# A change to a kernel

A Trainium2 kernel in raw Bass. Each change is traced through the code before it is run; then its result is given, and at the end why.

## The inputs

From the reference program:

~~~python
kernel_name = 'mk_sandwich_d2_jaxref_r8_0720e9'
~~~

The reference program's inputs, by name, type and shape:

~~~text
L0_attn_h: float32 [2, 512, 256]
L0_attn_wq: float32 [2048, 256]
L0_attn_bq: float32 [2048]
L0_attn_wk: float32 [2048, 256]
L0_attn_bk: float32 [2048]
L0_attn_wv: float32 [2048, 256]
L0_attn_bv: float32 [2048]
L0_attn_wo: float32 [256, 2048]
L0_attn_bo: float32 [256]
L0_attn_ln_g: float32 [256]
L0_attn_ln_b: float32 [256]
L0_ffn_gate_W_packed: int32 [2048, 128]
L0_ffn_gate_scales: float32 [2048, 8]
L0_ffn_up_W_packed: int32 [2048, 128]
L0_ffn_up_scales: float32 [2048, 8]
L0_ffn_down_W_packed: int32 [256, 1024]
L0_ffn_down_scales: float32 [256, 64]
L1_attn_W_qkv: float32 [768, 256]
L1_attn_W_out: float32 [256, 256]
L1_ffn_lut: float32 [16]
L1_ffn_gate_idx: int32 [688, 256]
L1_ffn_up_idx: int32 [688, 256]
L1_ffn_down_idx: int32 [256, 688]
~~~

## The kernel

This version passes the check below. Parts that the changes do not touch are left out, as marked.

~~~python
from contextlib import ExitStack
import concourse.bass as bass
from concourse import mybir
ALU = mybir.AluOpType
ACT = mybir.ActivationFunctionType
AX_X = mybir.AxisListType.X
F32 = mybir.dt.float32
F16 = mybir.dt.float16
BF16 = mybir.dt.bfloat16
FP8 = mybir.dt.float8e4
I32 = mybir.dt.int32
P = 128
B, S, D = 2, 512, 256
TPB = S // P
KC = D // P
HEADS, DK = 16, 128
HD = HEADS * DK
LN_EPS = 1e-5
MASKED = -1e30
X_SCALE = 16.0
W_SCALE = 256.0
STAGES = 4
P_SCALE = 64.0
UNITS = B * HEADS
W_COLS = 1024
W_PIECES = 4 * 4096 // W_COLS + 2
MLP = 2048
M_TILES = MLP // P
NIBBLES = 2
Q_BLOCK = 32
Q_ROWS = Q_BLOCK // NIBBLES
Q_COLS = 512
Q_PIECES = 3 * MLP // Q_COLS
FP4_AS_FP8 = 64.0
DW = 1024
FT = D // P
ATT_SCALE = 16.0
CUM_EPS = 1e-9
OUT1_SCALE = (D // 16) ** -0.5
INTER = 688
I_TILES = -(-INTER // P)
LUT = 16
GU_COLS = KC * 2 * INTER
DOWN_COLS = I_TILES * D
GU_PIECES = 4
L_PIECES = GU_PIECES + 2
def sandwich(nc, x_in, wqT, wkT, wvT, woT, bqT, bkT, bvT, bo, gT, bT, ropes, w1T, packed, scales, codes, lut, out):
    with ExitStack() as ctx:
        def sb(name, shape, dt):
            return ctx.enter_context(nc.sbuf_tensor(name, shape, dt))
        def sem(name):
            return ctx.enter_context(nc.semaphore(name))
        bank = [ctx.enter_context(nc.psum_tensor(f"bank{i}", [P, 512], F32)) for i in range(8)]
        acc_bank, S_bank, T_bank, proj_bank, o_bank = bank[0:2], bank[2:4], bank[4:6], bank[6], bank[7]
# ... lines 55 to 60 left out
        std = sb("std", [P, TPB], F32)
        rstd = sb("rstd", [P, TPB], F32)
        eps_ln = sb("eps_ln", [P, 1], F32)
        xTh = sb("xTh", [P, KC, B * S], F16)
        xTl = sb("xTl", [P, KC, B * S], F16)
        identf = sb("identf", [P, P], F32)
        identb = sb("identb", [P, P], BF16)
        maskb = sb("maskb", [P, P], BF16)
        zerob = sb("zerob", [P, 512], BF16)
        stage = sb("stage", [P, 2, 1024], F32)
        wh = [sb(f"w{n}h", [P, 4096], F16) for n in "qkvo"]
        wl = [sb(f"w{n}l", [P, 4096], F16) for n in "qkvo"]
        bias_q = sb("bias_q", [P, HEADS], F32)
        bias_k = sb("bias_k", [P, HEADS], F32)
        bias_v = sb("bias_v", [P, HEADS], F32)
        bo_row = sb("bo_row", [P, D], F32)
        ln_g = sb("ln_g", [P, KC], F32)
        ln_b = sb("ln_b", [P, KC], F32)
        rope = sb("rope", [P, 4, S], F32)
# ... lines 80 to 84 left out
        lut_row = sb("lut_row", [P, LUT], F32)
        w2dh = sb("w2dh", [P, DOWN_COLS], F16)
        w2dl = sb("w2dl", [P, DOWN_COLS], F16)
        qf = sb("qf", [P, 2, S], F32)
        xT = qf
        rc = sb("rc", [P, 2, S], F32)
        rs = sb("rs", [P, 2, S], F32)
        rr = sb("rr", [P, 2, S], F32)
        qkh = sb("qkh", [P, 2, 2, S], F16)
        qkl = sb("qkl", [P, 2, 2, S], F16)
        vh = sb("vh", [P, 2, S], F16)
        vl = sb("vl", [P, 2, S], F16)
        prob = sb("prob", [P, 2, TPB, S], F32)
        nmax = sb("nmax", [P, 2, TPB], F32)
        psum_row = sb("psum_row", [P, 2, TPB], F32)
        rinv = sb("rinv", [P, 2, TPB], F32)
        pTh = sb("pTh", [P, TPB, S], F16)
        pTl = sb("pTl", [P, TPB, S], F16)
        oh = sb("oh", [P, S], F16)
        ol = sb("ol", [P, S], F16)
        gel = qf
        inter = rc
        ih = [qkh[:, i, 0, :] for i in range(2)]
        il = [qkl[:, i, 0, :] for i in range(2)]
        G_bank, U_bank = S_bank, T_bank
        idx = [rope[:, 2 * i:2 * i + 2, :].rearrange("p f s -> p (f s)").bitcast(I32) for i in range(2)]
# ... lines 111 to 122 left out
        att = prob[:, 1, 1, :]
        ones = prob[:, 1, 2, :]
        atth = [pTh[:, i, :] for i in range(FT)]
        attl = [pTl[:, i, :] for i in range(FT)]
        fh = [w[:, :].rearrange("p (c n) -> p c n", c=NIBBLES) for w in wh[0:3]]
        fl = [w[:, :].rearrange("p (c n) -> p c n", c=NIBBLES) for w in wl[0:3]]
        qkv_bank = [[bank[2], bank[3], bank[4]], [bank[5], bank[6], bank[7]]]
        s_x = [sem("s_x0"), sem("s_x1")]
        s_small = sem("s_small")
        s_w = [sem("s_w0"), sem("s_w1")]
        s_out = sem("s_out")
        s_raw = [sem("s_raw0"), sem("s_raw1")]
        s_idx = [sem("s_idx0"), sem("s_idx1")]
        s_lut = sem("s_lut")
        d_bits = sem("d_bits")
        d_w32 = sem("d_w32")
        a_fh = sem("a_fh")
        d_fl = sem("d_fl")
        d_hot = sem("d_hot")
# ... lines 142 to 171 left out
        d_nrm = sem("d_nrm")
        d_vec = sem("d_vec")
        g_res = sem("g_res")
        t_xT = sem("t_xT")
        d_xT = sem("d_xT")
        a_xTh = sem("a_xTh")
        d_xTl = sem("d_xTl")
        a_wh = sem("a_wh")
        d_wl = sem("d_wl")
        t_proj = sem("t_proj")
        t_S = sem("t_S")
        t_T = sem("t_T")
        t_pv = sem("t_pv")
        t_op = sem("t_op")
        a_qk = sem("a_qk")
        a_exp = sem("a_exp")
        a_Th = sem("a_Th")
        a_qkh = sem("a_qkh")
        a_vh = sem("a_vh")
        a_oh = sem("a_oh")
# ... lines 192 to 194 left out
        d_vl = sem("d_vl")
        d_rinv = sem("d_rinv")
        d_ol = sem("d_ol")
# ... lines 198 to 208 left out
        def w_piece(j):
            return j * W_COLS // 4096, j * W_COLS % 4096
        def w_high(j):
            w, c0 = w_piece(j)
            return wh[w][:, c0:c0 + W_COLS] if w < 4 else w1h[:, c0 // DW, :]
        def w_low(j):
            w, c0 = w_piece(j)
            return wl[w][:, c0:c0 + W_COLS] if w < 4 else w1l[:, c0 // DW, :]
        def q_piece(j):
            c0 = j * Q_COLS % MLP
            return j * Q_COLS // MLP, slice(c0, c0 + Q_COLS)
        def l_piece(j):
            if j < GU_PIECES:
                n = GU_COLS // GU_PIECES
                return j * n, n, wh[3][:, j * n:(j + 1) * n], wl[3][:, j * n:(j + 1) * n]
            n = DOWN_COLS // (L_PIECES - GU_PIECES)
            c = (j - GU_PIECES) * n
            return GU_COLS + c, n, w2dh[:, c:c + n], w2dl[:, c:c + n]
        def i_rows(m):
            return min(P, INTER - m * P)
        def first(n):
            return isinstance(n, int) and n == 0
        block = ctx.enter_context(nc.Block())
        def pipeline(eng, step, finish_batch):
            def unit(n):
                return (n // HEADS, n % HEADS, n, n % 2) if 0 <= n < UNITS else None
            def around(n):
                return unit(n), unit(n + 1), unit(n - 1), unit(n - 2)
# ... lines 237 to 251 left out
        def _(sp):
            for b in range(B):
                sp.dma_start(x[:, b * TPB:(b + 1) * TPB, :], x_tok[:, b * TPB:(b + 1) * TPB, :]).then_inc(s_x[b], 16)
            for dst, src in ((bias_q, bqT), (bias_k, bkT), (bias_v, bvT), (ln_g, gT), (ln_b, bT)):
                sp.dma_start(dst[:, :], src).then_inc(s_small, 16)
            sp.dma_start(bo_row[:, :], bo.partition_broadcast(P)).then_inc(s_small, 16)
            sp.dma_start(rope[:, :, :], ropes.rearrange("f p s -> p f s")).then_inc(s_small, 16)
            for j in range(W_PIECES):
                w, c0 = w_piece(j)
                if j >= 2:
                    sp.wait_ge(d_wl, j - 1)
                if w == 4:
                    src = w1_dram[:, c0 // DW, :]
                    dst = stage[:, j % 2, :]
                elif w < 3:
                    src = w_dram[w][:, c0 // HD, c0 % HD:c0 % HD + W_COLS]
                    dst = stage[:, j % 2, :]
                else:
                    src = w_dram[w][:, c0 // D:(c0 + W_COLS) // D, :]
                    dst = stage[:, j % 2, :].rearrange("p (h n) -> p h n", n=D)
                sp.dma_start(dst, src).then_inc(s_w[j % 2], 16)
            sp.dma_start(lut_row[:, :], lut.partition_broadcast(P)).then_inc(s_lut, 16)
            sp.wait_ge(t_op, UNITS)
            for j in range(L_PIECES):
                if j >= 2:
                    sp.wait_ge(d_hot, LUT * (j - 1))
                c0, n, _, _ = l_piece(j)
                sp.dma_start(idx[j % 2][:, 0:n], codes[:, c0:c0 + n]).then_inc(s_idx[j % 2], 16)
            for j in range(Q_PIECES):
                w, cols = q_piece(j)
                if j >= 2:
                    sp.wait_ge(d_w32, NIBBLES * (j - 1))
                sp.dma_start(raw[:, j % 2, :], packed[w, :, cols]).then_inc(s_raw[j % 2], 16)
                for g in range(P // Q_ROWS):
                    sp.dma_start(scl[g * Q_ROWS:(g + 1) * Q_ROWS, j % 2, :],
                                 scales[w, g, cols].partition_broadcast(Q_ROWS)).then_inc(s_raw[j % 2], 16)
            for b in range(B):
                sp.wait_ge(d_x, STAGES * B - B + b + 1)
                sp.dma_start(out_tok[:, b * TPB:(b + 1) * TPB, :], x[:, b * TPB:(b + 1) * TPB, :]).then_inc(s_out, 16)
            sp.wait_ge(s_out, 16 * B)
        @block.gpsimd
        def _(pool):
# ... lines 294 to 305 left out
            for b in range(B):
# ... lines 307 to 309 left out
                last.then_inc(g_res, 1)
            def step(cur, nxt, prev, prev2):
                if nxt:
                    b, h, u, p = nxt
                    for w in range(2):
                        pool.wait_ge(a_qk, 2 * u + (w + 1))
                        pool.tensor_tensor(rc[:, w, :], qf[:, w, :], rope[:, 2 * w, :], ALU.mult).then_inc(g_cos, 1)
                        pool.wait_ge(g_cos, 2 * u + (w + 1))
                        pool.wait_ge(d_sin, 2 * u + (w + 1))
                        pool.tensor_tensor(rr[:, w, :], rc[:, w, :], rs[:, w, :], ALU.add).then_inc(g_rot, 1)
                    for w in range(2):
                        pool.wait_ge(a_qkh, 2 * u + (w + 1))
                        pool.tensor_tensor(qkl[:, p, w, :], rr[:, w, :], qkh[:, p, w, :], ALU.subtract).then_inc(g_qkl, 1)
            pipeline(pool, step, lambda b: None)
            for j in range(L_PIECES):
                _, cols, w_h, w_l = l_piece(j)
                for e in range(LUT):
                    n = j * LUT + e
                    pool.wait_ge(d_hot, n + 1)
                    if e:
                        pool.wait_ge(g_val, n)
                        pool.tensor_tensor(val[:, 0:cols], val[:, 0:cols], hot[n % 2][:, 0:cols], ALU.add).then_inc(g_val, 1)
                    else:
                        if j:
                            pool.wait_ge(g_w2l, j)
                        pool.tensor_copy(val[:, 0:cols], hot[n % 2][:, 0:cols]).then_inc(g_val, 1)
                pool.wait_ge(a_w2h, j + 1)
                pool.tensor_tensor(w_l, val[:, 0:cols], w_h, ALU.subtract).then_inc(g_w2l, 1)
            if STAGES < 2:
                return
            def low_inter(n, rows=P):
                pool.wait_ge(a_ih, n + 1)
                pool.tensor_tensor(il[n % 2][0:rows, :], inter[0:rows, n % 2, :], ih[n % 2][0:rows, :],
                                   ALU.subtract).then_inc(g_il, 1)
            for n in range(B * M_TILES):
                low_inter(n)
            if STAGES < 3:
                return
            for b in range(B):
                for f in range(FT):
                    n = b * FT + f
                    for w in range(2):
                        pool.wait_ge(a_expo, 2 * n + w + 1)
                        pool.tensor_tensor(phi[:, w, :], pos[:, w, :], expo[:, w, :], ALU.add).then_inc(g_phi, 1)
                    pool.wait_ge(d_cum, 2 * n + 2)
                    pool.tensor_tensor(num, phi[:, 0, :], kv_sum, ALU.mult).then_inc(g_num, 1)
                    pool.wait_ge(a_atth, n + 1)
                    pool.tensor_tensor(attl[f], att, atth[f], ALU.subtract).then_inc(g_attl, 1)
            if STAGES < 4:
                return
# ... lines 360 to 363 left out
        def _(act):
            def std_of(event):
                act.wait_ge(d_var, event + 1)
                act.activation(std[:, :], mv[:, :, 1], ACT.Sqrt, bias=eps_ln[:, 0:1]).then_inc(a_std, 1)
            act.wait_ge(g_const, 5)
            for e in range(2 * B):
                std_of(e)
            for n in range(B * KC):
                b, c = n // KC, n % KC
                act.wait_ge(d_xT, n + 1)
                act.activation(xTh[:, c, b * S:(b + 1) * S], xT[:, n % 2, :], ACT.Copy).then_inc(a_xTh, 1)
            for j in range(W_PIECES):
                w, c0 = w_piece(j)
                act.wait_ge(s_w[j % 2], 16 * (j // 2 + 1))
                act.activation(w_high(j), stage[:, j % 2, :], ACT.Copy, scale=W_SCALE).then_inc(a_wh, 1)
            def step(cur, nxt, prev, prev2):
                def take(w):
                    b, h, u, p = nxt
                    act.wait_ge(t_proj, 3 * u + (w + 1))
                    if not first(u):
                        act.wait_ge(g_rot, 2 * u + (w - 1))
                    act.activation(qf[:, w, :], proj_bank[:, :], ACT.Identity, scale=1 / (X_SCALE * W_SCALE),
                                   bias=(bias_q, bias_k)[w][:, bass.ds(h, 1)]).then_inc(a_qk, 1)
                def exp(q):
                    b, h, u, p = cur
                    n = (q + 1) * P
                    act.wait_ge(d_max, 4 * u + (q + 1))
                    act.activation(prob[:, p, q, 0:n], S_bank[q % 2][:, 0:n], ACT.Exp, bias=nmax[:, p, q:q + 1],
                                   accum_out=psum_row[:, p, q:q + 1]).then_inc(a_exp, 1)
                def high_T(q):
                    b, h, u, p = prev
                    act.wait_ge(t_T, 4 * u + (q + 1))
                    act.activation(pTh[:, 0:q + 1, q * P:(q + 1) * P],
                                   T_bank[q % 2][:, 0:(q + 1) * P].rearrange("p (k n) -> p k n", n=P),
                                   ACT.Copy).then_inc(a_Th, 1)
                def high_qk(w):
                    b, h, u, p = nxt
                    act.wait_ge(g_rot, 2 * u + (w + 1))
                    act.activation(qkh[:, p, w, :], rr[:, w, :], ACT.Copy).then_inc(a_qkh, 1)
                if nxt:
                    take(0)
                if cur:
                    exp(0)
                    exp(1)
                if prev:
                    high_T(0)
                    high_T(1)
                if nxt:
                    take(1)
                if cur:
                    exp(2)
                if prev:
                    high_T(2)
                if cur:
                    exp(3)
                if nxt:
                    high_qk(0)
                if prev:
                    high_T(3)
                if nxt:
                    high_qk(1)
                if prev:
                    b, h, u, p = prev
                    act.wait_ge(t_pv, u + 1)
                    act.activation(oh[:, :], o_bank[:, :], ACT.Identity, bias=bias_v[:, bass.ds(h, 1)]).then_inc(a_oh, 1)
                if nxt:
                    b, h, u, p = nxt
                    act.wait_ge(t_proj, 3 * u + 3)
                    act.activation(vh[:, p, :], proj_bank[:, :], ACT.Copy, scale=1 / (X_SCALE * W_SCALE)).then_inc(a_vh, 1)
            def finish_batch(b):
                std_of(2 * B + 2 * b)
                std_of(2 * B + 2 * b + 1)
            act.wait_ge(d_vec, 3)
            pipeline(act, step, finish_batch)
            for j in range(L_PIECES):
                _, cols, w_h, w_l = l_piece(j)
                act.wait_ge(g_val, LUT * (j + 1))
                act.activation(w_h, val[:, 0:cols], ACT.Copy).then_inc(a_w2h, 1)
            for j in range(Q_PIECES):
                w, cols = q_piece(j)
                for c in range(NIBBLES):
                    act.wait_ge(d_w32, NIBBLES * j + c + 1)
                    act.activation(fh[w][:, c, cols], w32[:, c, :], ACT.Copy, scale=W_SCALE * FP4_AS_FP8).then_inc(a_fh, 1)
            if STAGES < 2:
                return
            def high_xT(phase, b):
                for c in range(KC):
                    n = (phase * B + b) * KC + c
                    act.wait_ge(t_xT, n + 1)
                    act.activation(xTh[:, c, b * S:(b + 1) * S], T_bank[n % 2][:, :], ACT.Copy, scale=X_SCALE).then_inc(a_xTh, 1)
            def gated(n, func, rows=P):
                act.wait_ge(t_gate, n + 1)
                if n >= 2:
                    act.wait_ge(d_inter, n - 1)
                act.activation(gel[0:rows, n % 2, :], G_bank[n % 2][0:rows, :], func, scale=1 / (X_SCALE * W_SCALE)).then_inc(a_gelu, 1)
            def high_inter(n, rows=P):
                act.wait_ge(d_inter, n + 1)
                if n >= 2:
                    act.wait_ge(t_down, n - 1)
                act.activation(ih[n % 2][0:rows, :], inter[0:rows, n % 2, :], ACT.Copy).then_inc(a_ih, 1)
            for b in range(B):
                high_xT(1, b)
# ... lines 466 to 472 left out
            for b in range(B):
                high_xT(2, b)
                for f in range(FT):
                    n = b * FT + f
                    for w in range(2):
                        act.wait_ge(t_qkv, 3 * n + w + 1)
                        if n:
                            act.wait_ge(g_phi, 2 * (n - 1) + w + 1)
                        act.activation(pos[:, w, :], qkv_bank[n % 2][w][:, :], ACT.Relu, scale=1 / (X_SCALE * W_SCALE)).then_inc(a_pos, 1)
                        act.wait_ge(d_neg, 2 * n + w + 1)
                        act.activation(expo[:, w, :], neg[:, w, :], ACT.Exp, scale=1 / (X_SCALE * W_SCALE)).then_inc(a_expo, 1)
                    act.wait_ge(d_att, n + 1)
                    if b:
                        act.wait_ge(t_out1, b)
                    act.activation(atth[f], att, ACT.Copy).then_inc(a_atth, 1)
                std_of(6 * B + 2 * b)
                std_of(6 * B + 2 * b + 1)
# ... lines 490 to 499 left out
        def _(dve):
            def norm_of(event, src):
                for t in range(TPB):
                    last = dve.bn_stats(stats[:, t, :], src[:, t, :])
                last.then_inc(d_bn, 1)
                dve.wait_ge(d_bn, event + 1)
                for t in range(TPB):
                    last = dve.bn_aggr(mv[:, t, :], stats[:, t, :])
                last.then_inc(d_var, 1)
                dve.wait_ge(a_std, event + 1)
                dve.reciprocal(rstd[:, :], std[:, :]).then_inc(d_rstd, 1)
                dve.wait_ge(d_rstd, event + 1)
            def normalised(dst, src):
                for t in range(TPB):
                    last = dve.tensor_scalar(dst[:, t, :], src[:, t, :], mv[:, t, 0:1], rstd[:, t:t + 1],
                                             ALU.subtract, ALU.mult)
                return last
# ... lines 517 to 525 left out
            for v, scale in ((ln_g, X_SCALE), (ln_b, X_SCALE), (bias_v, P_SCALE)):
                dve.tensor_scalar(v[:, :], v[:, :], scale, None, ALU.mult).then_inc(d_vec, 1)
            dve.wait_ge(d_vec, 3)
            for n in range(B * KC):
                b, c = n // KC, n % KC
                dve.wait_ge(t_xT, n + 1)
                dve.tensor_scalar(xT[:, n % 2, :], T_bank[n % 2][:, :], ln_g[:, c:c + 1], ln_b[:, c:c + 1],
                                  ALU.mult, ALU.add).then_inc(d_xT, 1)
                dve.wait_ge(a_xTh, n + 1)
                dve.wait_ge(d_xT, n + 1)
                h = xTh[:, c, b * S:(b + 1) * S]
                dve.tensor_tensor(xTl[:, c, b * S:(b + 1) * S], xT[:, n % 2, :], h, ALU.subtract).then_inc(d_xTl, 1)
            for j in range(W_PIECES):
                w, c0 = w_piece(j)
                dve.wait_ge(a_wh, j + 1)
                dve.scalar_tensor_tensor(out=w_low(j), in0=stage[:, j % 2, :], scalar=W_SCALE, in1=w_high(j),
                                         op0=ALU.mult, op1=ALU.subtract).then_inc(d_wl, 1)
            def step(cur, nxt, prev, prev2):
                def top(q):
                    b, h, u, p = cur
                    dve.wait_ge(t_S, 4 * u + (q + 1))
                    dve.tensor_reduce(nmax[:, p, q:q + 1], S_bank[q % 2][:, 0:(q + 1) * P], AX_X, ALU.max,
                                      negate=True).then_inc(d_max, 1)
                def rotate(w):
                    b, h, u, p = nxt
                    dve.wait_ge(a_qk, 2 * u + (w + 1))
                    if not first(u):
                        dve.wait_ge(g_rot, 2 * u + (w - 1))
                    half = DK // 2
                    dve.tensor_tensor(rs[0:half, w, :], qf[half:DK, w, :], rope[half:DK, 2 * w + 1, :], ALU.mult)
                    dve.tensor_tensor(rs[half:DK, w, :], qf[0:half, w, :], rope[0:half, 2 * w + 1, :],
                                      ALU.mult).then_inc(d_sin, 1)
                def low_T(q):
                    b, h, u, p = prev
                    dve.wait_ge(a_Th, 4 * u + (q + 1))
                    dve.tensor_tensor(pTl[:, 0:q + 1, q * P:(q + 1) * P],
                                      T_bank[q % 2][:, 0:(q + 1) * P].rearrange("p (k n) -> p k n", n=P),
                                      pTh[:, 0:q + 1, q * P:(q + 1) * P], ALU.subtract).then_inc(d_Tl, 1)
                if cur:
                    top(0)
                if nxt:
                    rotate(0)
                if cur:
                    top(1)
                if prev:
                    low_T(0)
                    low_T(1)
                if cur:
                    top(2)
                if nxt:
                    rotate(1)
                if prev:
                    low_T(2)
                if cur:
                    top(3)
                if prev:
                    low_T(3)
                if cur:
                    b, h, u, p = cur
                    dve.wait_ge(a_exp, 4 * u + 4)
                    dve.reciprocal(rinv[:, p, :], psum_row[:, p, :]).then_inc(d_rinv, 1)
                    dve.wait_ge(d_rinv, u + 1)
                    for q in range(TPB):
                        row = prob[:, p, q, 0:(q + 1) * P]
                        dve.tensor_scalar(row, row, rinv[:, p, q:q + 1], P_SCALE, ALU.mult, ALU.mult).then_inc(d_prob, 1)
                if prev:
                    b, h, u, p = prev
                    dve.wait_ge(a_oh, u + 1)
                    dve.scalar_tensor_tensor(out=ol[:, :], in0=o_bank[:, :], scalar=bias_v[:, bass.ds(h, 1)],
                                             in1=oh[:, :], op0=ALU.add, op1=ALU.subtract).then_inc(d_ol, 1)
                if nxt:
                    b, h, u, p = nxt
                    dve.wait_ge(a_vh, u + 1)
                    dve.scalar_tensor_tensor(out=vl[:, p, :], in0=proj_bank[:, :], scalar=1 / (X_SCALE * W_SCALE),
                                             in1=vh[:, p, :], op0=ALU.mult, op1=ALU.subtract).then_inc(d_vl, 1)
            def add_norm(phase, b, last_phase=False):
                rows = slice(b * TPB, (b + 1) * TPB)
                n = phase * B + b
                dve.wait_ge(d_acc, n + 1)
                norm_of(2 * B + 2 * n if not last_phase else 2 * B + 2 * phase * B + b, y[:, :, :])
                normalised(y[:, :, :], y[:, :, :]).then_inc(d_y, 1)
                dve.wait_ge(d_y, n + 1)
                for t in range(TPB):
                    last = dve.tensor_tensor(x[:, b * TPB + t, :], x[:, b * TPB + t, :], y[:, t, :], ALU.add)
                last.then_inc(d_x, 1)
                if not last_phase:
                    dve.wait_ge(d_x, n + 1)
                    norm_of(2 * B + 2 * n + 1, x[:, rows, :])
                    normalised(nrm[:, rows, :], x[:, rows, :]).then_inc(d_nrm, 1)
            def acc_tile(t):
                return acc_bank[t // 2][:, t % 2 * D:t % 2 * D + D]
            def finish_batch(b):
                dve.wait_ge(t_op, HEADS * (b + 1))
                dve.wait_ge(g_res, b + 1)
                for t in range(TPB):
                    last = dve.scalar_tensor_tensor(out=y[:, t, :], in0=acc_tile(t), scalar=1 / (P_SCALE * W_SCALE),
                                                    in1=xa[:, b * TPB + t, :], op0=ALU.mult, op1=ALU.add)
                last.then_inc(d_acc, 1)
                add_norm(0, b)
            pipeline(dve, step, finish_batch)
            dve.wait_ge(s_lut, 16)
            dve.tensor_scalar(lut_row[:, :], lut_row[:, :], W_SCALE, None, ALU.mult).then_inc(d_vec, 1)
            dve.wait_ge(d_vec, 4)
            for j in range(L_PIECES):
                _, cols, w_h, w_l = l_piece(j)
                dve.wait_ge(s_idx[j % 2], 16 * (j // 2 + 1))
                for e in range(LUT):
# ... lines 633 to 635 left out
                    dve.tensor_scalar(hot[n % 2][:, 0:cols], idx[j % 2][:, 0:cols], float(e), lut_row[:, e:e + 1],
                                      ALU.is_equal, ALU.mult).then_inc(d_hot, 1)
            for j in range(Q_PIECES):
                w, cols = q_piece(j)
# ... lines 640 to 649 left out
                for c in range(NIBBLES):
                    code = bits[:, c, :].bitcast(FP8).rearrange("p (n e) -> p n e", e=4)[:, :, 0]
                    dve.tensor_tensor(w32[:, c, :], code, scl[:, j % 2, :], ALU.mult).then_inc(d_w32, 1)
                for c in range(NIBBLES):
                    dve.wait_ge(a_fh, NIBBLES * j + c + 1)
                    dve.scalar_tensor_tensor(out=fl[w][:, c, cols], in0=w32[:, c, :], scalar=W_SCALE * FP4_AS_FP8,
                                             in1=fh[w][:, c, cols], op0=ALU.mult, op1=ALU.subtract).then_inc(d_fl, 1)
            if STAGES < 2:
                return
            def low_xT(phase, b):
                for c in range(KC):
                    n = (phase * B + b) * KC + c
                    dve.wait_ge(a_xTh, n + 1)
                    h = xTh[:, c, b * S:(b + 1) * S]
                    dve.scalar_tensor_tensor(out=xTl[:, c, b * S:(b + 1) * S], in0=T_bank[n % 2][:, :], scalar=X_SCALE,
                                             in1=h, op0=ALU.mult, op1=ALU.subtract).then_inc(d_xTl, 1)
            def product_of(n, rows=P):
                dve.wait_ge(a_gelu, n + 1)
                dve.wait_ge(t_up, n + 1)
                if n >= 2:
                    dve.wait_ge(g_il, n - 1)
                dve.scalar_tensor_tensor(out=inter[0:rows, n % 2, :], in0=U_bank[n % 2][0:rows, :],
                                         scalar=1 / (X_SCALE * W_SCALE), in1=gel[0:rows, n % 2, :],
                                         op0=ALU.mult, op1=ALU.mult).then_inc(d_inter, 1)
            def take_sums(scale):
                for t in range(TPB):
                    last = dve.tensor_scalar(y[:, t, :], acc_tile(t), scale, None, ALU.mult)
                last.then_inc(d_acc, 1)
# ... lines 678 to 687 left out
            for b in range(B):
                low_xT(2, b)
                for f in range(FT):
# ... lines 691 to 697 left out
                    dve.scalar_tensor_tensor(out=kv, in0=v[:, :], scalar=ATT_SCALE / (X_SCALE * W_SCALE), in1=phi[:, 1, :],
                                             op0=ALU.mult, op1=ALU.mult).then_inc(d_kv, 1)
                    dve.wait_ge(d_kv, n + 1)
                    dve.tensor_tensor_scan(kv_sum, ones, kv, 0.0, ALU.mult, ALU.add).then_inc(d_cum, 1)
                    dve.tensor_tensor_scan(k_sum, ones, phi[:, 1, :], 0.0, ALU.mult, ALU.add).then_inc(d_cum, 1)
                    dve.wait_ge(d_cum, 2 * n + 2)
                    dve.tensor_tensor(den, phi[:, 0, :], k_sum, ALU.mult).then_inc(d_den, 1)
                    dve.wait_ge(d_den, 3 * n + 1)
                    dve.tensor_scalar(den, den, CUM_EPS, None, ALU.add).then_inc(d_den, 1)
                    dve.wait_ge(d_den, 3 * n + 2)
                    dve.reciprocal(den, den).then_inc(d_den, 1)
                    dve.wait_ge(d_den, 3 * n + 3)
                    dve.wait_ge(g_num, n + 1)
                    if n:
                        dve.wait_ge(g_attl, n)
                    dve.tensor_tensor(att, num, den, ALU.mult).then_inc(d_att, 1)
                dve.wait_ge(t_out1, b + 1)
                take_sums(OUT1_SCALE / (ATT_SCALE * W_SCALE))
# ... lines 716 to 726 left out
        def _(pe):
            def product(dst, lhs, rhs, start, stop, skip=False):
                terms = ((lhs[0], rhs[0]), (lhs[0], rhs[1]), (lhs[1], rhs[0]))
                for i, (l, r) in enumerate(terms):
                    last = pe.matmul(dst, l, r, start=start and i == 0, stop=stop and i == 2, skip_group_check=skip)
                return last
# ... lines 733 to 742 left out
            pe.wait_ge(d_xTl, B * KC)
            pe.wait_ge(d_wl, W_PIECES)
            def step(cur, nxt, prev, prev2):
                def scores(q):
                    b, h, u, p = cur
                    if q == 0:
                        pe.wait_ge(a_qkh, 2 * u + 2)
                        pe.wait_ge(g_qkl, 2 * u + 2)
                    if q >= 2 or not first(u):
                        pe.wait_ge(a_exp, 4 * u + (q - 1))
                    n = (q + 1) * P
                    qs = [a[:, p, 0, q * P:(q + 1) * P] for a in (qkh, qkl)]
                    ks = [a[:, p, 1, 0:n] for a in (qkh, qkl)]
                    product(S_bank[q % 2][:, 0:n], qs, ks, True, False)
                    pe.matmul(S_bank[q % 2][:, q * P:n], identb[:, :], maskb[:, :], start=False, stop=True).then_inc(t_S, 1)
                def project(w):
                    b, h, u, p = nxt
                    if w:
                        pe.wait_ge(a_qk, 2 * u + w)
                    elif not first(u):
                        pe.wait_ge(d_vl, u)
                    if w < 2:
                        for c in range(KC):
                            ws = [a[w][:, bass.ds(h * DK + c * HD, DK)] for a in (wh, wl)]
                            xs = [a[:, c, b * S:(b + 1) * S] for a in (xTh, xTl)]
                            last = product(proj_bank[:, :], ws, xs, c == 0, c == KC - 1)
                    else:
                        for t in range(TPB):
                            for c in range(KC):
                                xs = [a[:, c, b * S + t * P:b * S + (t + 1) * P] for a in (xTh, xTl)]
                                ws = [a[2][:, bass.ds(h * DK + c * HD, DK)] for a in (wh, wl)]
                                last = product(proj_bank[:, t * P:(t + 1) * P], xs, ws, c == 0, c == KC - 1)
                    last.then_inc(t_proj, 1)
                def turn(q):
                    b, h, u, p = prev
                    pe.wait_ge(d_prob, 4 * u + (q + 1))
                    if q >= 2 or not first(u):
                        pe.wait_ge(d_Tl, 4 * u + (q - 1))
                    for k in range(q + 1):
                        last = pe.transpose(T_bank[q % 2][:, k * P:(k + 1) * P], prob[:, p, q, k * P:(k + 1) * P],
                                            identf[:, :])
                    last.then_inc(t_T, 1)
                def weigh():
                    b, h, u, p = prev
                    pe.wait_ge(d_Tl, 4 * u + 4)
                    pe.wait_ge(d_vl, u + 1)
                    if not first(u):
                        pe.wait_ge(d_ol, u)
                    for k in range(TPB):
                        vs = [a[:, p, k * P:(k + 1) * P] for a in (vh, vl)]
                        ps = [a[:, k, k * P:S] for a in (pTh, pTl)]
                        last = product(o_bank[:, k * P:S], vs, ps, k == 0, k == TPB - 1)
                    last.then_inc(t_pv, 1)
                def out_project():
                    b, h, u, p = prev2
                    pe.wait_ge(d_ol, u + 1)
                    for t in range(TPB):
                        os_ = [a[:, t * P:(t + 1) * P] for a in (oh, ol)]
                        ws = [a[3][:, bass.ds(h * D, D)] for a in (wh, wl)]
                        last = product(acc_bank[t // 2][:, t % 2 * D:t % 2 * D + D], os_, ws, False, False, skip=True)
                    last.then_inc(t_op, 1)
                if cur:
                    scores(0)
                if prev2:
                    out_project()
                if nxt:
                    project(0)
                if cur:
                    scores(1)
                if prev:
                    turn(0)
                    turn(1)
                if nxt:
                    project(1)
                if cur:
                    scores(2)
                if prev:
                    turn(2)
                if cur:
                    scores(3)
                if prev:
                    turn(3)
                    weigh()
                if nxt:
                    project(2)
            def open_sums():
                for a in acc_bank:
                    pe.matmul(a[:, :], identb[:, :], zerob[:, :], start=True, stop=False, skip_group_check=True)
            def finish_batch(b):
                if b + 1 < B:
                    pe.wait_ge(d_acc, b + 1)
                    open_sums()
            open_sums()
            pipeline(pe, step, finish_batch)
            if STAGES < 2:
                return
            def turn_norm(phase, b, cols):
                pe.wait_ge(d_nrm, phase * B + b + 1)
                for c in range(KC):
                    n = (phase * B + b) * KC + c
                    if n >= 2:
                        pe.wait_ge(d_xTl, n - 1)
                    for t in range(TPB):
                        last = pe.transpose(T_bank[n % 2][:, t * P:(t + 1) * P], nrm[:, b * TPB + t, cols(c)], identf[:, :])
                    last.then_inc(t_xT, 1)
                pe.wait_ge(d_xTl, (phase * B + b + 1) * KC)
            def x_parts(b, c):
                return [a[:, c, b * S:(b + 1) * S] for a in (xTh, xTl)]
            def hidden(n, b, gate, up, rows=P):
                if n >= 2:
                    pe.wait_ge(a_gelu, n - 1)
                for c in range(KC):
                    last = product(G_bank[n % 2][0:rows, :], gate(c), x_parts(b, c), c == 0, c == KC - 1)
                last.then_inc(t_gate, 1)
                if n >= 2:
                    pe.wait_ge(d_inter, n - 1)
                for c in range(KC):
                    last = product(U_bank[n % 2][0:rows, :], up(c), x_parts(b, c), c == 0, c == KC - 1)
                last.then_inc(t_up, 1)
            def down(n, parts, rows=P):
                pe.wait_ge(g_il, n + 1)
                for t in range(TPB):
                    hs = [a[n % 2][0:rows, t * P:(t + 1) * P] for a in (ih, il)]
                    last = product(acc_bank[t // 2][:, t % 2 * D:t % 2 * D + D], hs, parts, False, False, skip=True)
                last.then_inc(t_down, 1)
            def even_odd(c):
                return slice(c, D, NIBBLES)
            def halves(c):
                return slice(c * P, (c + 1) * P)
# ... lines 872 to 917 left out
                        def cols(c, w):
                            o = (c * 2 + w) * INTER + m * P
                            return [a[:, o:o + r] for a in (wh[3], wl[3])]
# ... lines 921 to 924 left out
def kernel(**inputs):
# ... lines 926 to 933 left out
    scale = 1.0 / np.sqrt(DK)
    ropes = np.stack([np.cos(angle) * scale, turned * scale, np.cos(angle), turned]).astype(np.float32)
    def by_hidden(w):
        rows = w.shape[0]
        return w.reshape(rows, MLP // (NIBBLES * P), P, NIBBLES).transpose(0, 1, 3, 2).reshape(rows, MLP)
    def by_row(w, rows):
        return w.reshape(-1, rows, w.shape[1]).transpose(1, 0, 2).reshape(rows, -1)
# ... lines 941 to 959 left out
    args = [nc.dram_tensor(k, v.shape, mybir.dt.from_np(v.dtype), kind="ExternalInput").ap() for k, v in arrays.items()]
    args.append(nc.dram_tensor("out", (B, S, D), F32, kind="ExternalOutput").ap())
# ... lines 962 to 964 left out
~~~

## The check

Each version is built for the chip and then run in the instruction-level simulator with its race detector on. The run must end, and the outputs must be finite and agree with the reference within bounds. A version can fail by a data race, a semaphore race, a deadlock, NaN or inf, wrong values, a read of memory that it has not written, or a refusal by the build. The simulator fills memory that was never written with NaN and refuses most reads of bytes that still belong to an earlier tile. The race detector takes semaphore waits and drains, with what follows from them, as order. Queue order serves between TensorE's matmuls and transposes, except in the row-tile case below; on another engine it does not order a compute instruction's write after an earlier compute instruction's read, whatever the distance. It also counts as data races, when nothing orders them, two engines on one PSUM bank and 32-partition quadrant, reads included; two matmuls from different row tiles of one tiling mode into one bank and quadrant; and two Pool instructions in which different Q7 cores both read or both write the same 16 partitions, the cores being counted from each operand's start partition. A wait on an engine's compute instruction covers its earlier compute instructions. Most reads of SBUF or PSUM bytes last written under another tensor's name are refused, padding included.

## Change 1, to the kernel above

~~~diff
--- before.py
+++ after.py
@@ -67,7 +67,6 @@
         identb = sb("identb", [P, P], BF16)
         maskb = sb("maskb", [P, P], BF16)
         zerob = sb("zerob", [P, 512], BF16)
-        stage = sb("stage", [P, 2, 1024], F32)
         wh = [sb(f"w{n}h", [P, 4096], F16) for n in "qkvo"]
         wl = [sb(f"w{n}l", [P, 4096], F16) for n in "qkvo"]
         bias_q = sb("bias_q", [P, HEADS], F32)
@@ -92,12 +91,13 @@
         rr = sb("rr", [P, 2, S], F32)
         qkh = sb("qkh", [P, 2, 2, S], F16)
         qkl = sb("qkl", [P, 2, 2, S], F16)
-        vh = sb("vh", [P, 2, S], F16)
-        vl = sb("vl", [P, 2, S], F16)
+        vh = sb("vh", [P, S], F16)
+        vl = sb("vl", [P, S], F16)
         prob = sb("prob", [P, 2, TPB, S], F32)
         nmax = sb("nmax", [P, 2, TPB], F32)
         psum_row = sb("psum_row", [P, 2, TPB], F32)
         rinv = sb("rinv", [P, 2, TPB], F32)
+        stage = prob[:, :, :, :].rearrange("p a t n -> p (a t n)").rearrange("p (i n) -> p i n", n=W_COLS)
         pTh = sb("pTh", [P, TPB, S], F16)
         pTl = sb("pTl", [P, TPB, S], F16)
         oh = sb("oh", [P, S], F16)
@@ -129,7 +129,7 @@
         qkv_bank = [[bank[2], bank[3], bank[4]], [bank[5], bank[6], bank[7]]]
         s_x = [sem("s_x0"), sem("s_x1")]
         s_small = sem("s_small")
-        s_w = [sem("s_w0"), sem("s_w1")]
+        s_w = [sem(f"s_w{i}") for i in range(4)]
         s_out = sem("s_out")
         s_raw = [sem("s_raw0"), sem("s_raw1")]
         s_idx = [sem("s_idx0"), sem("s_idx1")]
@@ -178,7 +178,8 @@
         d_xTl = sem("d_xTl")
         a_wh = sem("a_wh")
         d_wl = sem("d_wl")
-        t_proj = sem("t_proj")
+        t_qk = sem("t_qk")
+        t_v = sem("t_v")
         t_S = sem("t_S")
         t_T = sem("t_T")
         t_pv = sem("t_pv")
@@ -258,18 +259,18 @@
             sp.dma_start(rope[:, :, :], ropes.rearrange("f p s -> p f s")).then_inc(s_small, 16)
             for j in range(W_PIECES):
                 w, c0 = w_piece(j)
-                if j >= 2:
-                    sp.wait_ge(d_wl, j - 1)
+                if j >= 4:
+                    sp.wait_ge(d_wl, j - 3)
                 if w == 4:
                     src = w1_dram[:, c0 // DW, :]
-                    dst = stage[:, j % 2, :]
+                    dst = stage[:, j % 4, :]
                 elif w < 3:
                     src = w_dram[w][:, c0 // HD, c0 % HD:c0 % HD + W_COLS]
-                    dst = stage[:, j % 2, :]
+                    dst = stage[:, j % 4, :]
                 else:
                     src = w_dram[w][:, c0 // D:(c0 + W_COLS) // D, :]
-                    dst = stage[:, j % 2, :].rearrange("p (h n) -> p h n", n=D)
-                sp.dma_start(dst, src).then_inc(s_w[j % 2], 16)
+                    dst = stage[:, j % 4, :].rearrange("p (h n) -> p h n", n=D)
+                sp.dma_start(dst, src).then_inc(s_w[j % 4], 16)
             sp.dma_start(lut_row[:, :], lut.partition_broadcast(P)).then_inc(s_lut, 16)
             sp.wait_ge(t_op, UNITS)
             for j in range(L_PIECES):
@@ -374,12 +375,12 @@
                 act.activation(xTh[:, c, b * S:(b + 1) * S], xT[:, n % 2, :], ACT.Copy).then_inc(a_xTh, 1)
             for j in range(W_PIECES):
                 w, c0 = w_piece(j)
-                act.wait_ge(s_w[j % 2], 16 * (j // 2 + 1))
-                act.activation(w_high(j), stage[:, j % 2, :], ACT.Copy, scale=W_SCALE).then_inc(a_wh, 1)
+                act.wait_ge(s_w[j % 4], 16 * (j // 4 + 1))
+                act.activation(w_high(j), stage[:, j % 4, :], ACT.Copy, scale=W_SCALE).then_inc(a_wh, 1)
             def step(cur, nxt, prev, prev2):
                 def take(w):
                     b, h, u, p = nxt
-                    act.wait_ge(t_proj, 3 * u + (w + 1))
+                    act.wait_ge(t_qk, 2 * u + (w + 1))
                     if not first(u):
                         act.wait_ge(g_rot, 2 * u + (w - 1))
                     act.activation(qf[:, w, :], proj_bank[:, :], ACT.Identity, scale=1 / (X_SCALE * W_SCALE),
@@ -405,31 +406,30 @@
                 if cur:
                     exp(0)
                     exp(1)
+                if prev2:
+                    b, h, u, p = prev2
+                    act.wait_ge(t_pv, u + 1)
+                    act.activation(oh[:, :], o_bank[:, :], ACT.Identity, bias=bias_v[:, bass.ds(h, 1)]).then_inc(a_oh, 1)
+                if nxt:
+                    take(1)
                 if prev:
                     high_T(0)
                     high_T(1)
-                if nxt:
-                    take(1)
                 if cur:
                     exp(2)
+                if nxt:
+                    high_qk(0)
                 if prev:
                     high_T(2)
                 if cur:
                     exp(3)
-                if nxt:
-                    high_qk(0)
                 if prev:
+                    b, h, u, p = prev
+                    act.wait_ge(t_v, u + 1)
+                    act.activation(vh[:, :], proj_bank[:, :], ACT.Copy, scale=1 / (X_SCALE * W_SCALE)).then_inc(a_vh, 1)
                     high_T(3)
                 if nxt:
                     high_qk(1)
-                if prev:
-                    b, h, u, p = prev
-                    act.wait_ge(t_pv, u + 1)
-                    act.activation(oh[:, :], o_bank[:, :], ACT.Identity, bias=bias_v[:, bass.ds(h, 1)]).then_inc(a_oh, 1)
-                if nxt:
-                    b, h, u, p = nxt
-                    act.wait_ge(t_proj, 3 * u + 3)
-                    act.activation(vh[:, p, :], proj_bank[:, :], ACT.Copy, scale=1 / (X_SCALE * W_SCALE)).then_inc(a_vh, 1)
             def finish_batch(b):
                 std_of(2 * B + 2 * b)
                 std_of(2 * B + 2 * b + 1)
@@ -538,7 +538,7 @@
             for j in range(W_PIECES):
                 w, c0 = w_piece(j)
                 dve.wait_ge(a_wh, j + 1)
-                dve.scalar_tensor_tensor(out=w_low(j), in0=stage[:, j % 2, :], scalar=W_SCALE, in1=w_high(j),
+                dve.scalar_tensor_tensor(out=w_low(j), in0=stage[:, j % 4, :], scalar=W_SCALE, in1=w_high(j),
                                          op0=ALU.mult, op1=ALU.subtract).then_inc(d_wl, 1)
             def step(cur, nxt, prev, prev2):
                 def top(q):
@@ -563,10 +563,14 @@
                                       pTh[:, 0:q + 1, q * P:(q + 1) * P], ALU.subtract).then_inc(d_Tl, 1)
                 if cur:
                     top(0)
+                    top(1)
                 if nxt:
                     rotate(0)
-                if cur:
-                    top(1)
+                if prev2:
+                    b, h, u, p = prev2
+                    dve.wait_ge(a_oh, u + 1)
+                    dve.scalar_tensor_tensor(out=ol[:, :], in0=o_bank[:, :], scalar=bias_v[:, bass.ds(h, 1)],
+                                             in1=oh[:, :], op0=ALU.add, op1=ALU.subtract).then_inc(d_ol, 1)
                 if prev:
                     low_T(0)
                     low_T(1)
@@ -579,6 +583,10 @@
                 if cur:
                     top(3)
                 if prev:
+                    b, h, u, p = prev
+                    dve.wait_ge(a_vh, u + 1)
+                    dve.scalar_tensor_tensor(out=vl[:, :], in0=proj_bank[:, :], scalar=1 / (X_SCALE * W_SCALE),
+                                             in1=vh[:, :], op0=ALU.mult, op1=ALU.subtract).then_inc(d_vl, 1)
                     low_T(3)
                 if cur:
                     b, h, u, p = cur
@@ -588,16 +596,6 @@
                     for q in range(TPB):
                         row = prob[:, p, q, 0:(q + 1) * P]
                         dve.tensor_scalar(row, row, rinv[:, p, q:q + 1], P_SCALE, ALU.mult, ALU.mult).then_inc(d_prob, 1)
-                if prev:
-                    b, h, u, p = prev
-                    dve.wait_ge(a_oh, u + 1)
-                    dve.scalar_tensor_tensor(out=ol[:, :], in0=o_bank[:, :], scalar=bias_v[:, bass.ds(h, 1)],
-                                             in1=oh[:, :], op0=ALU.add, op1=ALU.subtract).then_inc(d_ol, 1)
-                if nxt:
-                    b, h, u, p = nxt
-                    dve.wait_ge(a_vh, u + 1)
-                    dve.scalar_tensor_tensor(out=vl[:, p, :], in0=proj_bank[:, :], scalar=1 / (X_SCALE * W_SCALE),
-                                             in1=vh[:, p, :], op0=ALU.mult, op1=ALU.subtract).then_inc(d_vl, 1)
             def add_norm(phase, b, last_phase=False):
                 rows = slice(b * TPB, (b + 1) * TPB)
                 n = phase * B + b
@@ -758,21 +756,28 @@
                 def project(w):
                     b, h, u, p = nxt
                     if w:
-                        pe.wait_ge(a_qk, 2 * u + w)
-                    elif not first(u):
+                        pe.wait_ge(a_qk, 2 * u + 1)
+                    elif not isinstance(u, int) or u >= 3:
+                        pe.wait_ge(d_vl, u - 2)
+                    elif u:
+                        pe.wait_ge(a_qk, 2 * u)
+                    for c in range(KC):
+                        ws = [a[w][:, bass.ds(h * DK + c * HD, DK)] for a in (wh, wl)]
+                        xs = [a[:, c, b * S:(b + 1) * S] for a in (xTh, xTl)]
+                        last = product(proj_bank[:, :], ws, xs, c == 0, c == KC - 1)
+                    last.then_inc(t_qk, 1)
+                def project_v():
+                    if nxt:
+                        pe.wait_ge(a_qk, 2 * nxt[2] + 2)
+                    b, h, u, p = prev
+                    if not nxt:
                         pe.wait_ge(d_vl, u)
-                    if w < 2:
+                    for t in range(TPB):
                         for c in range(KC):
-                            ws = [a[w][:, bass.ds(h * DK + c * HD, DK)] for a in (wh, wl)]
-                            xs = [a[:, c, b * S:(b + 1) * S] for a in (xTh, xTl)]
-                            last = product(proj_bank[:, :], ws, xs, c == 0, c == KC - 1)
-                    else:
-                        for t in range(TPB):
-                            for c in range(KC):
-                                xs = [a[:, c, b * S + t * P:b * S + (t + 1) * P] for a in (xTh, xTl)]
-                                ws = [a[2][:, bass.ds(h * DK + c * HD, DK)] for a in (wh, wl)]
-                                last = product(proj_bank[:, t * P:(t + 1) * P], xs, ws, c == 0, c == KC - 1)
-                    last.then_inc(t_proj, 1)
+                            xs = [a[:, c, b * S + t * P:b * S + (t + 1) * P] for a in (xTh, xTl)]
+                            ws = [a[2][:, bass.ds(h * DK + c * HD, DK)] for a in (wh, wl)]
+                            last = product(proj_bank[:, t * P:(t + 1) * P], xs, ws, c == 0, c == KC - 1)
+                    last.then_inc(t_v, 1)
                 def turn(q):
                     b, h, u, p = prev
                     pe.wait_ge(d_prob, 4 * u + (q + 1))
@@ -783,13 +788,13 @@
                                             identf[:, :])
                     last.then_inc(t_T, 1)
                 def weigh():
-                    b, h, u, p = prev
+                    b, h, u, p = prev2
                     pe.wait_ge(d_Tl, 4 * u + 4)
                     pe.wait_ge(d_vl, u + 1)
                     if not first(u):
                         pe.wait_ge(d_ol, u)
                     for k in range(TPB):
-                        vs = [a[:, p, k * P:(k + 1) * P] for a in (vh, vl)]
+                        vs = [a[:, k * P:(k + 1) * P] for a in (vh, vl)]
                         ps = [a[:, k, k * P:S] for a in (pTh, pTl)]
                         last = product(o_bank[:, k * P:S], vs, ps, k == 0, k == TPB - 1)
                     last.then_inc(t_pv, 1)
@@ -801,19 +806,18 @@
                         ws = [a[3][:, bass.ds(h * D, D)] for a in (wh, wl)]
                         last = product(acc_bank[t // 2][:, t % 2 * D:t % 2 * D + D], os_, ws, False, False, skip=True)
                     last.then_inc(t_op, 1)
-                if cur:
-                    scores(0)
-                if prev2:
-                    out_project()
                 if nxt:
                     project(0)
                 if cur:
+                    scores(0)
                     scores(1)
+                if prev2:
+                    weigh()
+                if nxt:
+                    project(1)
                 if prev:
                     turn(0)
                     turn(1)
-                if nxt:
-                    project(1)
                 if cur:
                     scores(2)
                 if prev:
@@ -821,10 +825,10 @@
                 if cur:
                     scores(3)
                 if prev:
+                    project_v()
                     turn(3)
-                    weigh()
-                if nxt:
-                    project(2)
+                if prev2:
+                    out_project()
             def open_sums():
                 for a in acc_bank:
                     pe.matmul(a[:, :], identb[:, :], zerob[:, :], start=True, stop=False, skip_group_check=True)
~~~

### Trace

1. The hunks in order.
 - `stage` loses its own tensor and becomes a view of `prob` with 1024-column slots. `vh` and `vl` drop to one buffer each.
 - `s_w` grows to four semaphores, and `t_proj` splits into `t_qk` and `t_v`.
 - SP, ACT and DVE use `stage[:, j % 4, :]`.
 - ACT `step`: `oh` now serves prev2, `vh` now serves prev, and `take(1)` and `high_qk(0)` move up.
 - DVE `step`: `top(1)` moves up, `ol` serves prev2, and `vl` serves prev before `low_T(3)`.
 - PE: `project` covers q and k only, `project_v` is new for prev, `weigh` serves prev2, and `out_project` goes last.

2. Shape of `stage`. `prob` holds 2*4*512 = 4096 fp32 per partition, so n=1024 gives i=4 slots. The rearrange merges contiguous dims and keeps partitions in dim 0. SBUF use shrinks. The name in memory stays `prob`, so no cross-name read arises from it.

3. Staging loop, W_PIECES = 18. Pieces 0..3 load freely. Piece 4 waits `d_wl` 1, so piece 0 has been read by DVE, and by ACT before it through `a_wh`. Piece 17 waits `d_wl` 14, which is piece 13, the same slot 1. ACT waits `16 * (j // 4 + 1)`: j=4 gives 32 on `s_w[0]`. Two DMAs on one semaphore are never in flight together, because j+4 follows `d_wl` of j; the Trainium skill's DMA page warns of exactly that sharing. This holds.

4. Can `exp` overwrite `prob` while staging is still read? `exp(0)` waits `d_max`; `top(0)` sits behind all `w_low` work on DVE and also waits `t_S`, while PE opened with `pe.wait_ge(d_wl, W_PIECES)`. DVE itself waited `a_wh` for every piece, so ACT's own reads are covered too. Closed.

5. `pipeline` is partly left out. The printed `around(n)` gives cur=n, nxt=n+1, prev=n-1, prev2=n-2, and the old `out_project` needed prev2 = 31. Steps therefore run from -1 to 33, through one helper shared by the engines.

6. `proj_bank` (bank 6). In step n it carries q and k of n+1, then v of n-1.
 - `project(0)`: u=0 has no pipeline user before it. u=1 waits `a_qk` 2 and u=2 waits `a_qk` 4, since steps -1 and 0 have no prev. u=3 (step 2) waits `d_vl` 1, set by vl(0) in step 1. u=20 (step 19) waits `d_vl` 18, vl(17) of step 18.
 - Would a register-valued u below 3 break the first branch? Step 1 still has prev2 None, so it differs in form from the steady steps; steps with all four units begin at n=2, u=3. The hidden loop bounds decide the rest.
 - `project(1)` waits `take(0)`. `project_v` waits `a_qk` 2*(n+1)+2, which is `take(1)`; at n=1 that is 6.
 - Without nxt, n=31 has prev=30 and waits `d_vl` 30, which is vl(29) from step 30; n=32 waits 31. Each matches the last reader.

7. `vh`/`vl` with one buffer. In step n ACT writes v(n-1). The old v(n-2) is read by `weigh` in the same step. ACT has already waited `t_pv` for n-2 at `oh`, ahead of `vh`. DVE's `vl` follows `a_vh`. DVE's older read of `vh` is covered because `weigh` waited `d_vl`. Closed.

8. `pTh`/`pTl` are single as well, and `weigh` is now a step late. `high_T(0)` of n-1 comes after `oh`, whose `act.wait_ge(t_pv, u + 1)` covers `weigh` of n-2; that `weigh` waited `d_Tl` 4u+4, so DVE's reads of `pTh` are done too. `low_T(0)` waits `a_Th`, which follows. At n=1 there is no earlier content. Closed.

9. `oh`/`ol` and `o_bank`. `out_project(u-1)` ends step n-1 on PE and `weigh(u)` comes later on PE, so `t_pv` u+1 covers its reads; `weigh` also waits `d_ol` u, which covers DVE's reads of `oh` and `o_bank`. ACT reads bank 7 first, DVE after `a_oh`, and PE writes only after `d_ol`. No bank collision there.

10. S and T banks. `scores(0)` waits `a_exp` 4u-1 (exp(2) of u-1) and `scores(1)` waits 4u. `exp(q)` follows `top(q)` by `d_max`. `turn(2)` waits `d_Tl` 4u+1 and `turn(3)` waits 4u+2. The moved `top(1)` and `exp(0)` are on different banks.

11. Deadlock, steady step.
 - PE: project0, scores0, scores1, weigh, project1, turn0, turn1, scores2, turn2, scores3, project_v, turn3, out_project.
 - ACT: take0, exp0, exp1, oh, take1, high_T0, high_T1, exp2, high_qk0, high_T2, exp3, vh, high_T3, high_qk1.
 - DVE: top0, top1, rotate0, ol, low_T0, low_T1, top2, rotate1, low_T2, top3, vl, low_T3, prob.
 - `weigh` needs only step n-1 results. `oh` needs `weigh`; `take(1)` needs project1. turn2 needs low_T0, which needs ol and high_T0, both before it. exp2 needs top2, which needs scores2 and high_T1. exp3 needs top3, behind rotate1 (take1) and low_T2 (high_T2). `vh` needs project_v, which needs scores3 (exp1) and take1. No cycle.
 - Pool: rr(0) needs take0 and rotate0, so high_qk0 can proceed; rr(1) needs take1 and rotate1, before high_qk1. Pool then takes both `a_qkh`. Fine.

12. Edges. n=0: ACT runs take0, exp0, exp1, take1, exp2, high_qk0, exp3, high_qk1; rotate1 between top2 and top3 needs take1, which is earlier. n=33: `weigh(31)` waits `d_Tl` 128, `d_vl` 32, `d_ol` 31, all from step 32; then oh, ol, out_project follow.

13. `finish_batch(0)`. The old out_project(15) and out_project(16) ran in steps 17 and 18, and still do; PE's `open_sums` must lie between them, so the call falls after step 17. DVE then waits `t_op` 16; the end of PE's step 17 needs only DVE work of step 17 (low_T1, ol). No cycle.

14. `qkh` double buffer with `high_qk(0)` earlier: the reader of that half, scores of n-1, ended before exp(3) of n-1 on ACT. `rr` is guarded by Pool's own `a_qkh` waits. Later code starts from `sp.wait_ge(t_op, UNITS)`, which now covers the last `oh` and `ol`.

15. The aliases in lines 111 to 122 are not printed; no printed line shows them clashing with `stage` inside `prob`, and staging ends before the pipeline. The riskiest new access is the single `pTh`/`vh` rewrite against the delayed `weigh`; `act.wait_ge(t_pv, u + 1)` ahead of `high_T(0)` closes it. The forecast is a pass, with the hidden `pipeline` lines and aliases as the remaining doubt.

Verdict before the run: it passes the check (chance of passing: 86 in 100).

### Result

The version passed the check.

## Why change 1 passed

A near version failed with a data race:

~~~text
PsumBankConflict: PSUM bank conflict (core 0): Activation READ(bank6) and the earlier PE WRITE(bank6) both use PSUM bank 6, partitions 0-31, and nothing orders them: the earlier instruction is PE instruction #33 and engine Activation is only synchronized with PE instructions through #30.
Prior Instruction I-3587 :  PE Matmult out=[dt.float32@bank6_set:[[512, 128], [1, 512]]] in=[dt.float16@xTh_set:[[2048, 128], [1, 512]], dt.float16@wql_set+128:[[4096, 128], [1, 128]]] start_tensor_calc=False stop_tensor_calc=False tile_size=(128, 128) tile_position=(0, 0) 
[cut]
~~~

From that version to this one:

~~~diff
--- before.py
+++ after.py
@@ -760,4 +760,6 @@
                     elif not isinstance(u, int) or u >= 3:
                         pe.wait_ge(d_vl, u - 2)
+                    elif u:
+                        pe.wait_ge(a_qk, 2 * u)
                     for c in range(KC):
                         ws = [a[w][:, bass.ds(h * DK + c * HD, DK)] for a in (wh, wl)]
~~~

Bank 6, `proj_bank`, is where it could most easily have broken. q, k and v of different units share it, and PE may overwrite it only after ACT or DVE has read it.

From u=3 on, `project(0)` waits `d_vl` u-2. That wait covers v, and `project_v` on PE had earlier waited `pe.wait_ge(a_qk, 2 * nxt[2] + 2)`, so the k read is covered too. Units 1 and 2 have no `project_v` before them. The last reader there is `take(1)` of the preceding unit, and `elif u: pe.wait_ge(a_qk, 2 * u)` waits for it with values 2 and 4.

The near version lacked exactly those two lines. Its message names a PE matmul writing bank 6 from `wql_set+128` and `xTh_set`, with start and stop both false. That is the third term of `product` at h=1, c=0, so `project(0)` of unit 1. Activation was synchronized with PE only through #30, while the write is #33. The ACT read is likely `take(1)` of unit 0, which the message does not name. The deciding rule is stated in the message and the check: two engines on one PSUM bank and partition quadrant must be ordered. The Trainium skill's PSUM page agrees and describes a hardware collision. Unit 2 lacked the wait as well, but the message reports only unit 1.

The trace in hindsight. The forecast was right. Step 6 decided it: it gave `a_qk` 2 for u=1, `a_qk` 4 for u=2 and `d_vl` from u=3, and the recount confirms all of them, along with the final `d_vl` 30 and 31. Step 15 ranked the `pTh`/`vh` rewrite as riskiest, whereas the failure the near version showed lay in bank 6. Steps 5 and 13 inferred the step range and the place of `finish_batch` from the left-out `pipeline` lines, and step 15 left the unprinted aliases open. For this check the pass settles those doubts.

To carry over. When projections sharing one PSUM bank are re-timed across pipeline steps, check the wait before each overwrite separately for the first units: a steady-state wait on the last reader does not cover units where that reader has not yet run.
